# A change to a kernel

A Trainium2 kernel in Tile. Each change is traced through the code before it is run; then its result is given, and at the end why.

## The inputs

From the reference program:

~~~python
kernel_name = 'mk_adj_preln_d4_adj_512_9f3484'
~~~

The reference program's inputs, by name, type and shape:

~~~text
x: float32 [3327, 512]
adj: int32 [3327, 3327]
L0_gnn_W: float32 [8, 512, 64]
L0_gnn_a1: float32 [8, 64]
L0_gnn_a2: float32 [8, 64]
L1_gnn_W: float32 [512, 512]
L1_gnn_a_l: float32 [4, 128]
L1_gnn_a_r: float32 [4, 128]
L2_gnn_W: float32 [512, 512]
L2_gnn_a: float32 [1, 8, 128]
L3_gnn_W_self: float32 [512, 512]
L3_gnn_b_self: float32 [512]
L3_gnn_W_nb: float32 [512, 512]
L3_gnn_b_nb: float32 [512]
L3_gnn_W_comb: float32 [1024, 512]
L3_gnn_b_comb: float32 [512]
~~~

## The kernel

This version passes the check below. Parts that the changes do not touch are left out, as marked.

~~~python
from contextlib import ExitStack
import concourse.bass as bass
import concourse.tile as tile
from concourse import mybir
from concourse.masks import make_identity
from concourse._compat import with_exitstack
F32 = mybir.dt.float32
BF16 = mybir.dt.bfloat16
I32 = mybir.dt.int32
U32 = mybir.dt.uint32
FP8 = mybir.dt.float8e4
F32R = mybir.dt.float32r
# ... lines 13 to 17 left out
P = 128
# ... lines 19 to 21 left out
BIG = 2.0 ** 30
S2_MAX = 30.0
S_CLIP = 40.0
GP_ON_DVE = [(5, 12, 19), tuple(range(18, 26)), (4, 9, 14, 19, 24)]
KIND = "bssvv"
@with_exitstack
def tile_gnn(ctx: ExitStack, tc: tile.TileContext, x, adj, W0, a01, W1, al, ar, W2, a2,
             Ws, bs, Wn, bn, Wc, bc, out):
    nc = tc.nc
    N, D = x.shape
    NT = (N + P - 1) // P
    KC = D // P
    main = ctx.enter_context(ExitStack())
    def pn(t):
        return min(P, N - t * P)
    PER = 4
    chunks = [(t, min(PER, NT - t)) for t in range(0, NT, PER)]
    where = {t0 + k: (c, k) for c, (t0, n) in enumerate(chunks) for k in range(n)}
    JG = [(0, 6), (6, 6), (12, 6), (18, 4), (22, 4)]
    JM = max(n for _, n in JG)
    jwhere = {j0 + i: (g, i) for g, (j0, n) in enumerate(JG) for i in range(n)}
    heads = [8, 4, 8]
    WMAX = PER * P
    const = main.enter_context(tc.tile_pool(name="const", bufs=1))
    dram = main.enter_context(tc.tile_pool(name="scratch", bufs=1, space=DRAM))
    ps = main.enter_context(tc.tile_pool(name="ps", bufs=2, space=PSUM))
# ... lines 48 to 61 left out
    bias = const.tile([P, D], F32, name="bias")
# ... lines 63 to 68 left out
    maskd = [[dram.tile([P, nt, nj, P], FP8, name=f"mask_{c}_{g}") for g, (_, nj) in enumerate(JG)]
             for c, (_, nt) in enumerate(chunks)]
    s1d = [dram.tile([NT, H, P], F32, name=f"s1_{l}") for l, H in enumerate(heads)]
    def dims(l):
        H = heads[l]
        DA = D // H + 1
        AO = -(-(3 * DA + 1) // 8) * 8 if l != 1 else 3 * DA + 1
        return H, DA, AO, 2 * AO
    abd = []
    for l in range(3):
        H, DA, AO, HW = dims(l)
        if l == 1:
            abd.append([dram.tile([H, 2, P, nj, AO], BF16, name=f"ab{l}_{g}") if KIND[g] == "b" else
                        dram.tile([H, 2, P, nj, 2 * DA], F32, name=f"ab{l}_{g}") for g, (_, nj) in enumerate(JG)])
        else:
            abd.append([dram.tile([H, P, nj, HW], BF16, name=f"ab{l}_{g}") for g, (_, nj) in enumerate(JG)])
# ... lines 85 to 87 left out
    def x_rows(l, t):
        if l == 0:
            return x[t * P:t * P + pn(t), :]
        c, k = where[t]
        return xs[l][c][k * P:k * P + pn(t), :]
    mk = main.enter_context(tc.tile_pool(name="mk", bufs=6))
    work = main.enter_context(ExitStack())
    pre = work.enter_context(tc.tile_pool(name="pre", bufs=2))
    def transposed(src, pool, name, bufs=2, behind=None):
        tp = ps.tile([P, KC, P], F32, name="tp", bufs=2)
        for k in range(KC):
            tr = nc.tensor.transpose(tp[:, k, :], src[:, k * P:(k + 1) * P], ident)
            if k == 0 and behind:
                after(tr, behind)
        dst = pool.tile([P, KC, P], F32, name=name, bufs=bufs)
        copied.append(nc.scalar.copy(dst, tp).ins.name)
        return dst
    def after(inst, name):
        tc.add_manual_dep(inst.ins, name, mybir.DependencyInfo(mybir.DependencyClass.NoSync,
                                                               mybir.DependencyReason.SCHED_ONLY))
    stored = {}
    gone = []
    stats = []
    copied = []
    WW = D // 2 + 8
    def load_comb(i):
        wc = pre.tile([P, KC, 2 * WW], F32, name="w")
        wc = wc[:, :, :D]
        ld = nc.sync.dma_start(wc, Wc[i * D:(i + 1) * D, :].rearrange("(c p) o -> p c o", p=P))
        after(ld, stored["gate"])
        return wc
    class Fusion:
# ... lines 120 to 122 left out
        def load(self, k, behind):
            self.w[k] = pre.tile([P, D], F32, name="xt")
            after(nc.gpsimd.dma_start(self.w[k], self.w_src[k * P:(k + 1) * P, :]), behind)
        def block(self, k, behind):
            w = self.w.pop(k)
            wT = transposed(w, pre, "hT", 2, behind)
            pw = ps.tile([P, D], F32, name="mm")
            for m in range(KC):
                nc.tensor.matmul(pw, wT[:, m, :], self.wc[:, m, :], start=(m == 0), stop=(m == KC - 1))
            nc.scalar.copy(w, pw)
            nc.gpsimd.dma_start(Xd[self.i][k * P:(k + 1) * P, :], w)
        def load_biases(self):
            if self.i == 0:
                after(nc.gpsimd.dma_start(bias, bc.partition_broadcast(P)), stored["gate"])
            self.b = pre.tile([P, KC], F32, name="bv", bufs=1)
            with nc.allow_non_contiguous_dma(reason="512 values"):
                after(nc.gpsimd.dma_start(self.b, self.b_src.rearrange("(c p) -> p c", p=P)), stored["gate"])
        def biases(self, behind):
            pb = ps.tile([P, D], F32, name="mm")
            for m in range(KC):
                mm = nc.tensor.matmul(pb, self.b[:, m:m + 1].to_broadcast([P, P]), self.wc[:, m, :],
                                      start=(m == 0), stop=(m == KC - 1))
                if m == 0:
                    after(mm, behind)
            nc.vector.tensor_add(bias, bias, pb)
    def load_mask(pool, t, g):
        hooks.done += 1
        n = pn(t)
        c, k = where[t]
        j0, nj = JG[g]
        w = min(nj * P, N - j0 * P)
        at = pool.tile([P, JM * P], BF16, name="at", bufs=3)
        if n < P:
            nc.vector.memset(at, 0.0)
        elif w < nj * P:
            nc.vector.memset(at[:, w:nj * P], 0.0)
        ld = nc.gpsimd.dma_start(at[:n, :w], adj[t * P:t * P + n, j0 * P:j0 * P + w])
        if gone:
            after(ld, gone[-2] if len(gone) > 1 else stored[NT - 1])
        tp = ps.tile([P, 8, P], BF16, name="tp", bufs=2)
        for j in range(nj):
# ... lines 164 to 185 stand in the diff
                        loops.append((v[:, k, t0 + k - j0, :].bitcast(U32), dg1[:, t0 + k, :].bitcast(U32)))
            tiles.append(v)
        if self_loops != "later":
            set_loops(loops)
        return (tiles, loops) if self_loops == "later" else tiles
    def set_loops(loops, behind=None):
        for to, d in loops:
            cp = nc.gpsimd.tensor_copy(to, d)
            if behind:
                after(cp, behind)
    class Layer:
        pass
    DH = D // 8
    a_srcs = [a01, (al, ar), (a2[0, :, :DH], a2[0, :, DH:])]
    def open_layer(l):
        L = Layer()
        L.l = l
        L.to_store = []
        if l == 3:
            L.w = []
            for i in range(2):
                w = pre.tile([P, KC, 2 * WW], F32, name="w")[:, :, :D]
                after(nc.sync.dma_start(w, Xd[i].rearrange("(c p) o -> p c o", p=P)), stored["gate"])
                L.w.append(w)
            return L
        H = heads[l]
        DK = D // H
        H2 = H // 2
        w = pre.tile([P, KC, 2 * WW], F32, name="w")[:, :, :2 * (D // 2 + H)]
        L.w = w.rearrange("p c (f o) -> p c f o", f=2)
# ... lines 216 to 229 stand in the diff
                    ld = nc.sync.dma_start(dst, W[k * P:(k + 1) * P, f * (D // 2):(f + 1) * (D // 2)])
                    if l:
                        after(ld, stored["gate"])
        def fold(i, k):
            pr = pre.tile([P, 2, H2, DK], F32, name="e" if l or i else "AB", bufs=1)
            m = (nc.gpsimd if l == 0 and i else nc.vector).tensor_mul(
                pr, L.w[:, k, :, :D // 2].rearrange("p f (g o) -> p f g o", g=H2), av[i])
# ... lines 237 to 248 stand in the diff
        nc.vector.memset(L.s12, 0.0)
        return L
    def norm(xt, pool, behind=None):
        st = pre.tile([P, 6], F32, name="st", bufs=4)
        bn = nc.vector.bn_stats(st, xt)
        if behind:
            after(bn, behind)
        mv = pre.tile([P, 4], F32, name="mv", bufs=4)
        stats.append(nc.vector.bn_aggr(mv[:, 0:2], st).ins.name)
        nc.gpsimd.tensor_scalar(mv[:, 2:3], mv[:, 1:2], EPS, None, op0=ALU.add)
        nc.gpsimd.tensor_tensor(mv[:, 2:3], mv[:, 2:3], neghalf, ALU.pow)
        nc.gpsimd.tensor_scalar(mv[:, 3:4], mv[:, 0:1], mv[:, 2:3], -1.0, op0=ALU.mult, op1=ALU.mult)
        return mv
    def normed(xt, mv, pool, behind=None):
        h = pool.tile([P, D], F32, name="h", bufs=2)
        act = nc.scalar.activation(h, xt, AF.Relu, bias=mv[:, 3:4], scale=mv[:, 2:3])
        if behind:
            after(act, behind)
        return h
    def high(v):
# ... lines 269 to 271 left out
    def pieces(L, t, AB, pool, first, behind=None):
        l = L.l
        g, jj = jwhere[t]
        H, DA, AO, HW = dims(l)
        o, two = (t % 2, 2) if first else (0, 1)
        if o == 0:
            L.pt = pool.tile([P, H, 2, two, AO] if l == 1 else [P, H, two, HW], BF16, name="pt", bufs=3 if first else 2)
        pt = L.pt
        nc.gpsimd.memset(pt[:, :, :, o, 3 * DA:AO] if l == 1 else
                         pt[:, :, o].rearrange("p h (a w) -> p h a w", a=2)[..., 3 * DA:AO], 1.0)
        def dst(s, a):
            if l == 1:
                return pt[:, :, a, o, s * DA:(s + 1) * DA]
            return pt[:, :, o, a * AO + s * DA:a * AO + (s + 1) * DA]
        r = pool.tile([P, 2, H, DA], F32, name="r", bufs=2 if first else 1)
        sb = nc.vector.tensor_sub(r, AB, high(AB))
        if behind:
            after(sb, behind)
        for a in range(2):
            cp = nc.scalar.copy(dst(0, a), high(AB[:, a]))
            if behind:
                after(cp, behind)
        for a in range(2):
            nc.gpsimd.tensor_sub(dst(2, a), r[:, a], high(r[:, a]))
        for a in range(2):
            nc.scalar.copy(dst(1, a), high(r[:, a]))
        js = slice(jj + 1 - two, jj + 1)
        if o == two - 1 and l == 1:
# ... lines 300 to 305 stand in the diff
    def projected(L, t, hT, first):
        l, n = L.l, pn(t)
        H, DA, AO, HW = dims(l)
        H2 = H // 2
# ... lines 310 to 317 stand in the diff
            pws.append(pw)
        return pws
    def scaled(L, t, pws, pool, first, behind=None):
        H, DA, AO, HW = dims(L.l)
        DK, H2 = DA - 1, H // 2
        s2 = L.s12[:, 1, t, :]
        AB = pool.tile([P, 2, H, DA], F32, name="AB", bufs=2 if first else 1)
        ex = nc.scalar.activation(AB[:, 0, :, DK], s2, AF.Exp)
        if behind:
            after(ex, behind)
        nc.scalar.activation(AB[:, 1, :, DK], s2, AF.Exp, scale=SLOPE)
        for f in range(2):
            hs = slice(f * H2, (f + 1) * H2)
            nc.vector.tensor_mul(AB[:, :, hs, :DK],
                                 pws[f][:, None, :D // 2].rearrange("p a (h d) -> p a h d", h=H2).to_broadcast([P, 2, H2, DK]),
                                 AB[:, :, hs, DK:DA].to_broadcast([P, 2, H2, DK]))
        return AB
    def parts(L, t, AB, pool, first, behind=None):
        l = L.l
        g, jj = jwhere[t]
        H, DA, AO, HW = dims(l)
        H2 = H // 2
        if l == 1 and KIND[g] != "b":
            for f in range(2):
                hs = slice(f * H2, (f + 1) * H2)
                pt = pool.tile([P, H2, 2, 2, DA], F32R, name="pt", bufs=2)
                v = pt.rearrange("p h a s d -> p s a h d")
                cp = nc.scalar.copy(v[:, 0], AB[:, :, hs])
                if behind:
                    after(cp, behind)
                nc.vector.tensor_sub(v[:, 1], AB[:, :, hs], v[:, 0].bitcast(F32))
                L.to_store.append((abd[l][g][hs, :, :, jj, :].rearrange("h a p w -> p h a w"),
                                   pt.rearrange("p h a s d -> p h a (s d)").bitcast(F32)))
        else:
            pieces(L, t, AB, pool, first, behind)
        if t == JG[g][0] + JG[g][1] - 1:
            js = slice(JG[g][0], t + 1)
            nc.vector.tensor_scalar(L.ks2[:, js], L.s12[:, 1, js, :], BIG, None, op0=ALU.mult)
            nc.vector.tensor_scalar(L.ns2[:, js], L.s12[:, 1, js, :], -1.0, None, op0=ALU.mult)
    def project_last(L, t, hT, i, behind=None):
        n = pn(t)
        c, kk = where[t]
        g, jj = jwhere[t]
        pw = ps.tile([P, D], F32, name="mm")
        for k in range(KC):
            mm = nc.tensor.matmul(pw, hT[:, k, :], L.w[i][:, k, :], start=(k == 0), stop=(k == KC - 1))
            if k == 0 and behind:
                after(mm, behind)
        L.mm = mm.ins.name
        if i == 0:
            def add():
                y = pre.tile([P, D], F32, name="AB", bufs=1)
                sm = nc.vector.tensor_add(y, pw, bias)
                if behind:
                    after(sm, stats[-chunks[-1][1]])
# ... lines 373 to 376 left out
        else:
            pt = pre.tile([P, 2, D], F32R, name="pt")
            nc.scalar.copy(pt[:, 0], pw)
            nc.vector.tensor_sub(pt[:, 1], pw, pt[:, 0].bitcast(F32))
            nc.sync.dma_start(y2d[g][:, jj], pt.bitcast(F32))
    def send_s1(L, t, pool, first):
        c, k = where[t]
        t0, nt = chunks[c]
        if k + 1 < nt:
            return
        H = heads[L.l]
        tps = ps.tile([PER * H, P], F32, name="mm" if first else "tp", bufs=2)
# ... lines 389 to 392 left out
    def node_stages(L, t, get_x, pool, first=False):
# ... lines 394 to 414 left out
        if first:
            return [lambda: (q.update(x=get_x()), statistics(), relu()), turn,
                    lambda: parts(L, t, scaled(L, t, projected(L, t, q["hT"], first), pool, first), pool, first), send]
        stages = [lambda: q.update(x=get_x()), statistics, relu, turn]
        if L.l == 3:
            return stages + [lambda: project_last(L, t, q["hT"], 1), own]
        return stages + [lambda: q.update(pw=projected(L, t, q["hT"], first)),
                         lambda: q.update(AB=scaled(L, t, q["pw"], pool, first, behind())),
                         lambda: parts(L, t, q["AB"], pool, first, behind()), send]
    def close_terms(L):
        l = L.l
        H = heads[l]
        s2v = L.s12[:, 1].rearrange("p t h -> p h t")
        ex = pre.tile([P, 2 * H], F32, name="ex", bufs=1)
        nc.vector.tensor_reduce(ex[:, :H], s2v, AX.X, ALU.max)
        nc.vector.tensor_reduce(ex[:, H:], s2v, AX.X, ALU.min)
        nc.vector.tensor_scalar(ex[:, H:], ex[:, H:], -1.0, None, op0=ALU.mult)
        tp = ps.tile([2 * H, P], F32, name="tp", bufs=2)
        nc.tensor.transpose(tp, ex, ident)
        m = pre.tile([16, 1], F32, name="mx", bufs=1)
        nc.vector.tensor_reduce(m[:2 * H], tp, AX.X, ALU.max)
        dgm = pre.tile([16, 16], F32, name="dgm", bufs=1)
        nc.vector.tensor_scalar(dgm[:2 * H, :2 * H], ident[:2 * H, :2 * H], m[:2 * H], None, op0=ALU.mult)
        pM = ps.tile([P, 2 * H], F32, name="mm")
        nc.tensor.matmul(pM, ones_row[:2 * H, :], dgm[:2 * H, :2 * H], start=True, stop=True)
        M = pre.tile([P, 2 * H], F32, name="M", bufs=1)
        nc.vector.tensor_copy(M, pM)
        fl = pre.tile([1, 1], F32, name="fl", bufs=1)
        nc.vector.tensor_reduce(fl, M[0:1, :], AX.X, ALU.max)
        nc.vector.tensor_scalar(fl, fl, S2_MAX, None, op0=ALU.is_gt)
        nc.vector.tensor_max(flagf, flagf, fl)
        L.c = pre.tile([P, NT, 2, H], F32, name="cpm")
        Mb = M[:, None, :H].to_broadcast([P, NT, H])
        s1v = L.s12[:, 0]
        uv = pre.tile([P, D], F32, name="e", bufs=1)
        u, v = [uv[:, o:o + NT * H].rearrange("p (t h) -> p t h", h=H) for o in (0, D // 2)]
        nc.vector.tensor_scalar(u, Mb, SLOPE, None, op0=ALU.mult)
        nc.vector.tensor_scalar(v, s1v, 1.0 - SLOPE, None, op0=ALU.mult)
        nc.vector.tensor_sub(L.c[:, :, 0, :], v, u)
        nc.vector.scalar_tensor_tensor(L.c[:, :, 0, :], Mb, -1.0, L.c[:, :, 0, :], op0=ALU.mult, op1=ALU.min)
        nc.vector.tensor_add(v, v, Mb)
        nc.vector.tensor_max(v, v, u)
        nc.vector.tensor_scalar(L.c[:, :, 1, :], v, -1.0, None, op0=ALU.mult)
        nc.scalar.activation(L.c, L.c, AF.Exp)
    class Hooks:
        def __init__(self):
            self.masks, self.tiles, self.flying, self.small, self.done = [], [], [], [], 0
        def run(self, every, n, masks=1, steps=1):
            for st in list(self.flying):
                for _ in range(min(steps, len(st))):
                    st.pop(0)()
                if not st:
                    self.flying.remove(st)
            if self.small:
                self.small.pop(0)()
            if self.tiles and n % every == 0:
                st = self.tiles.pop(0)
                st.pop(0)()
                self.flying.append(st)
            for _ in range(masks):
                if self.masks:
                    self.masks.pop(0)()
        def drain(self):
            while self.tiles or self.flying:
                self.run(1, 0, 0)
    def real(a, g, ks, th):
        nj = JG[g][1]
        k0, k1 = ks[0], ks[-1] + 1
        t = mp.tile([P, 2, nj, P], F32R, name="ts" if KIND[g] == "s" else "tv", bufs=3 if KIND[g] == "s" else 2)
# ... lines 484 to 502 stand in the diff
            for h in range(H):
                if last and h == H - 1:
                    for k in range(nt):
                        x_last[t0 + k] = load_x(l, t0 + k, mp, "A", A_BUFS[l], behind=gone[-1])
                    fusion = close()
                    if fusion:
# ... lines 509 to 516 stand in the diff
                    for g, (_, nj) in enumerate(JG):
                        if l == 1:
                            tl = mp.tile([P, JM * 2 * DA], F32R, name="ab", bufs=7)
                            two = KIND[g] != "b"
                            w = 2 * DA if two else AO
# ... lines 522 to 557 stand in the diff
                deg = l == 0 and h == 0
                for a in range(2 if l == 1 else 1):
                    passes = [(range(k0, min(nt, k0 + 2)), range(NT)) for k0 in range(0, nt, 2)]
                    if c == 0 and h == 0 and a == 0:
                        cut = JG[-1][0]
                        passes = [(ks, range(0, cut)) for ks, _ in passes] + [(ks, range(cut, NT)) for ks, _ in passes]
                    acc = {}
                    for ks, js in passes:
                        thr = {}
                        for j in js:
                            g, jj = jwhere[j]
                            if l == 1 and KIND[g] != "b" and g not in thr:
                                thr[g] = real(a, g, ks, th)
                            for k in ks:
                                if j == 0:
                                    acc[k] = accs.tile([P, 512], F32, name="acc")
                                if g in thr:
                                    mm = nc.tensor.matmul(acc[k][:, :2 * DA], thr[g][:, k - ks[0], jj, :], ab[a][g][:, jj, :],
                                                     start=(j == 0), stop=(j == NT - 1), skip_group_check=True)
                                elif l == 1:
                                    mm = nc.tensor.matmul(acc[k][:, :3 * DA], th[a][g][:, k, jj, :], ab[a][g][:, jj, :3 * DA],
                                                     start=(j == 0), stop=(j == NT - 1), skip_group_check=True)
                                else:
                                    o = 1 if deg else 0
                                    nc.tensor.matmul(acc[k][:, :3 * DA + o], th[0][g][:, k, jj, :],
                                                     ab[0][g][:, jj, :3 * DA + o], start=(j == 0), stop=False,
                                                     skip_group_check=True)
                                    mm = nc.tensor.matmul(acc[k][:, AO:AO + 3 * DA + o], th[1][g][:, k, jj, :],
                                                     ab[0][g][:, jj, AO:AO + 3 * DA + o], start=False, stop=(j == NT - 1),
                                                     skip_group_check=True)
                            if j == JG[3][0]:
                                late = mm.ins.name
                        if l == 2 and last and h == H - 1:
                            load_y2(yp, 0, late)
                        if js[-1] != NT - 1:
                            continue
                        for k in ks:
# ... lines 595 to 600 left out
                            if deg:
                                n = pn(t0 + k)
                                nc.vector.tensor_reduce(deg2[:n, t0 + k:t0 + k + 1],
                                                        acc[k][:n, 3 * DA:AO + 3 * DA + 1:AO], AX.X, ALU.add)
                        gone.append(mm.ins.name)
                        hooks.run(1 if last else 3, hook, 2 if hook % 2 and c == 0 or hook % 3 == 0 and c else 1, 2 if last else 1)
                        hook += 1
                    if a == 0:
                        for pu, mu in flip:
                            nc.vector.tensor_tensor(pu, pu, mu, ALU.bitwise_xor)
                        if h == H - 1 and not last:
                            pending = loops
                if h == H - 1 and not last:
                    set_loops(pending, gone[-2])
# ... lines 615 to 617 left out
                nc.vector.tensor_mul(Rv, Rv, L.c[:, t0:t0 + nt, :, h:h + 1].to_broadcast([P, nt, 2, DA]))
                num = R[:, :, 0, :]
                nc.vector.tensor_add(num[:, :nt], Rv[:, :, 0, :], Rv[:, :, 1, :])
                rc = mp.tile([P, PER, 1], F32, name="rc")
                nc.vector.tensor_scalar(rc[:, :nt], num[:, :nt, DK:DA], S_MIN, None, op0=ALU.max)
                nc.vector.reciprocal(rc[:, :nt], rc[:, :nt])
                for k in range(nt):
                    nc.vector.tensor_scalar(A[k][:, h * DK:(h + 1) * DK], num[:, k, :DK], rc[:, k], None, op0=ALU.mult)
                if deg:
                    dv = slice(t0, t0 + nt)
                    nc.vector.tensor_scalar(rdeg2[:, dv], deg2[:, dv], 2.0, None, op0=ALU.max)
                    nc.vector.reciprocal(rdeg2[:, dv], rdeg2[:, dv])
                if h == H - 2 and not last:
                    while l == 0 and hooks.done < (t0 + nt + chunks[c + 1][1]) * len(JG):
                        hooks.masks.pop(0)()
                    nmasks, loops = mask_tiles(c + 1, "later") if l == 1 else (mask_tiles(c + 1), [])
            masks = nmasks
            hooks.tiles += [node_stages(N_, t0 + k, lambda t=t0 + k, a=A[k]: finish(l, t, a), pre) for k in range(nt)]
        hooks.run(1, 0, 0)
        fusion = close()
        if fusion:
            for k in range(2):
                fusion.block(k, gone[-1])
            fusion.biases(gone[-1])
        adds = run_left()
        hooks.drain()
        for add in adds:
            add()
        if fusion:
            for k in range(2, KC):
                fusion.load(k, gone[-1])
                fusion.block(k, gone[-1])
        for add in run_left():
            add()
    y2 = []
    def load_y2(pool, g, name=None):
        tl = pool.tile([P, JG[g][1], 2, D], F32R, name=f"y2_{g}", bufs=1)
        ld = nc.gpsimd.dma_start(tl.bitcast(F32), y2d[g])
        if name:
            tc.add_manual_dep(ld.ins, name, mybir.DependencyInfo(mybir.DependencyClass.Sync,
                                                                 mybir.DependencyReason.DATA))
        y2.append(tl)
    x_last = {}
    def load_x(l, t, pool, *name, behind=None):
        n = pn(t)
        xt = pool.tile([P, D], F32, name=name[0], bufs=name[1])
        if n < P:
            st = (nc.gpsimd if behind else nc.vector).memset(xt, 0.0)
# ... lines 666 to 673 stand in the diff
        xt = x_last.pop(t) if t in x_last else load_x(l, t, pre, "xt", 2)
        e = pre.tile([P, D], F32, name="e", bufs=1)
        nc.scalar.activation(e, a, AF.Relu, scale=-1.0)
        nc.scalar.activation(e, e, AF.Exp, scale=-1.0)
        nc.vector.scalar_tensor_tensor(e, e, -1.0, a, op0=ALU.add, op1=ALU.max)
        nc.gpsimd.tensor_add(xt, xt, e)
        nc.gpsimd.dma_start(x_rows(l + 1, t), xt[:n])
        return xt
    hooks = Hooks()
    def lay_out(pool, *tags):
        for name, n, dt, bufs in tags:
            pool.tile([P, n], dt, name=name, bufs=bufs)
    left = []
    def run_left():
        adds = [project() for project in left]
        left.clear()
        return adds
    rp = work.enter_context(tc.tile_pool(name="rows", bufs=1))
    lay_out(rp, ("s1b", WMAX, F32, 2))
    masking = ExitStack()
    bp = masking.enter_context(tc.tile_pool(name="pieces", bufs=1))
    lay_out(bp, ("ab", JM * 400, BF16, 7))
    ip = masking.enter_context(tc.tile_pool(name="masks", bufs=1))
    with tc.tile_pool(name="first", bufs=1) as fp:
        lay_out(fp, ("pt", 16 * 400, BF16, 3), ("AB", 1040, F32, 2), ("r", 1040, F32, 2), ("hT", D, F32, 2))
        xa = []
        def first_x(t, lead=6):
            while len(xa) < min(NT, t + lead):
                u = len(xa)
# ... lines 703 to 728 stand in the diff
            yp = main.enter_context(tc.tile_pool(name="early", bufs=1, side="right", reuse_waits="tile"))
        mp = att.enter_context(tc.tile_pool(name=f"att{l}", bufs=1, reuse_waits="tile"))
        lay_out(mp, *tags[l])
        nxt = []
        def open_next():
            nxt.extend([open_layer(l + 1), Fusion(l, load_comb(l)) if l < 2 else None])
            return nxt[0]
        def close():
            return nxt[1]
        attention(L, hooks, open_next, close)
        att.close()
        if l == 0:
            masking.close()
        L = nxt[0]
    dm = const.tile([P, 1], F32, name="dm")
    nc.vector.tensor_reduce(dm, deg2, AX.X, ALU.min)
    dt = ps.tile([1, P], F32, name="tp", bufs=2)
    nc.tensor.transpose(dt, dm, ident)
    dr = const.tile([1, 1], F32, name="dr")
    nc.vector.tensor_reduce(dr, dt, AX.X, ALU.min)
    nc.vector.tensor_scalar(dr, dr, 1.0, None, op0=ALU.is_lt)
    nc.vector.tensor_max(flagf, flagf, dr)
    work.close()
    with tc.tile_pool(name="agg", bufs=1, reuse_waits="tile") as op:
        y2n = [(f"y2_{g}", nj * 2 * D, F32R, 1) for g, (_, nj) in enumerate(JG)]
        lay_out(op, ("y1", D, F32, 3), ("xo", D, F32, 3), ("o", D, F32, 3), y2n[4], ("gap", 40 * 1024, FP8, 1),
                y2n[3], ("mf", JM * P, F32R, 6), y2n[1], y2n[2])
        rows = {}
        def own_rows(t):
            n = pn(t)
# ... lines 759 to 761 left out
            xt = op.tile([P, D], F32, name="xo", bufs=3)
            nc.sync.dma_start(xt[:n], x_rows(3, t))
            rows[t] = y1, xt
        m0 = mask_tiles(0)
        for g in range(1, len(JG)):
# ... lines 767 to 769 left out
        for c, (t0, nt) in enumerate(chunks):
            masks = m0 if c == 0 else mask_tiles(c)
            kss = [range(nt)] if c == 0 else [[k] for k in range(nt)]
            for ks in kss:
                acc = {k: accs.tile([P, 512], F32, name="acc") for k in ks}
                for g, (j0, nj) in enumerate(JG):
                    for k in ks:
                        mf = op.tile([P, JM, P], F32R, name="mf", bufs=6)
                        if g % 2:
                            nc.vector.tensor_copy(mf[:, :nj], masks[g][:, k])
                        else:
                            nc.scalar.copy(mf[:, :nj], masks[g][:, k])
                        for jj in range(nj):
                            for s in range(2):
                                nc.tensor.matmul(acc[k], mf[:, jj, :], y2[g][:, jj, s, :],
                                                 start=(j0 + jj == 0 and s == 0), stop=(j0 + jj == NT - 1 and s == 1))
                for k in ks:
                    t = t0 + k
                    n = pn(t)
                    if t not in rows:
                        own_rows(t)
                    y1, xt = rows[t]
                    o = op.tile([P, D], F32, name="o", bufs=3)
                    nc.vector.scalar_tensor_tensor(o[:n], acc[k][:n], rdeg2[:n, t:t + 1], y1[:n], op0=ALU.mult, op1=ALU.add)
                    nc.vector.scalar_tensor_tensor(o[:n], o[:n], 0.0, xt[:n], op0=ALU.max, op1=ALU.add)
# ... lines 795 to 803 left out
def general_path(ctx: ExitStack, tc: tile.TileContext, x, adj, W0, a01, W1, al, ar, W2, a2,
                 Ws, bs, Wn, bn, Wc, bc, out):
    nc = tc.nc
    N, D = x.shape
    NT = (N + P - 1) // P
    KC = D // P
    HD = 8
    DH = D // HD
    DA = DH + 1
    def pn(t):
        return min(P, N - t * P)
    per = 6
    chunks, t0 = [], 0
# ... lines 817 to 822 left out
    WMAX = max(n for _, n in chunks) * P
# ... lines 824 to 826 left out
    const = ctx.enter_context(tc.tile_pool(name="gp_const", bufs=1))
    dram = ctx.enter_context(tc.tile_pool(name="gp_scratch", bufs=1, space=DRAM))
    ps = ctx.enter_context(tc.tile_pool(name="gp_ps", bufs=2, space=PSUM))
# ... lines 830 to 843 left out
    def x_rows(l, t):
        if l == 0:
            return x[t * P:t * P + pn(t), :]
        c, k = where[t]
        return xs[l][c][k * P:k * P + pn(t), :]
    def layernorm_relu(pool, l, t):
        n = pn(t)
        xt = pool.tile([P, D], F32, name="xt", bufs=3)
        nc.sync.dma_start(xt[:n], x_rows(l, t))
        st = pool.tile([P, 6], F32, name="st")
# ... lines 854 to 863 left out
    def transposed(pool, src, n, name):
        tp = ps.tile([P, KC, P], F32, name="tp")
        for k in range(KC):
            nc.tensor.transpose(tp[:, k, :n], src[:n, k * P:(k + 1) * P], ident[:n, :n])
        dst = pool.tile([P, KC, P], F32, name=name)
# ... lines 869 to 884 left out
    def load_mask(pool, t):
        n = pn(t)
        c, k = where[t]
        cols = slice(k * P, (k + 1) * P)
        for j0 in range(0, NT, QT):
            nj = min(QT, NT - j0)
            w = min(nj * P, N - j0 * P)
            at = pool.tile([P, QT * P], BF16, name="at", bufs=3)
            if n < P:
                nc.vector.memset(at, 0.0)
            elif w < nj * P:
                nc.vector.memset(at[:, w:nj * P], 0.0)
            nc.gpsimd.dma_start(at[:n, :w], adj[t * P:t * P + n, j0 * P:j0 * P + w])
            tp = ps.tile([P, 8, P], BF16, name="tp")
            for j in range(nj):
                nc.tensor.transpose(tp[:, j, :], at[:, j * P:(j + 1) * P], identb)
            nc.vector.tensor_scalar(maskT[c][:, j0:j0 + nj, cols], tp[:, :nj, :], 0.0, None, op0=ALU.is_gt, saturate=False)
            if j0 <= t < j0 + nj:
                nc.vector.tensor_scalar(dg[0][:, t, :], tp[:, t - j0, :], 0.0, None, op0=ALU.is_gt, saturate=False)
                nc.vector.tensor_tensor(dg[1][:, t, :], tp[:, t - j0, :], negI, ALU.is_gt, saturate=False)
# ... lines 905 to 907 left out
        dp = ps.tile([P, 1], F32, name="mm")
# ... lines 909 to 919 left out
    def exact_maximum(H, pool, u):
        for c, (t0, nt) in enumerate(chunks):
            w_ = wid[c]
            cm = pool.tile([P, per, HD], F32, name="cm")
            for h in range(H):
                run = pool.tile([P, WMAX], F32, name="run", bufs=1)
# ... lines 926 to 932 left out
                for k in range(nt):
                    n = pn(t0 + k)
                    tp = ps.tile([P, P], F32, name="tp")
                    nc.tensor.transpose(tp[:n], run[:, k * P:k * P + n], ident)
                    nc.vector.tensor_reduce(cm[:n, k, h:h + 1], tp[:n], AX.X, ALU.max)
            for k in range(nt):
                n = pn(t0 + k)
                tp = ps.tile([HD, P], F32, name="tp")
# ... lines 941 to 957 left out
    def attention(l, H, w_src, a_src):
        DK = D // H
        sub = HD // H
        rows = dram.tile([H, 2, N], F32, name=f"growterms{l}")
        with tc.tile_pool(name=f"gp_pre{l}", bufs=2) as pre:
# ... lines 963 to 967 left out
            with tc.tile_pool(name=f"gp_score{l}", bufs=2) as sp:
# ... lines 969 to 975 left out
            s1 = pre.tile([HD, N], F32, name="s1", bufs=1)
            def project(lp, t, hT):
                n = pn(t)
                pw = ps.tile([P, D], F32, name="mm")
# ... lines 980 to 982 left out
                p2 = ps.tile([P, HD], F32, name="mm")
# ... lines 984 to 987 left out
                p1 = ps.tile([HD, P], F32, name="mm")
# ... lines 989 to 991 left out
            with tc.tile_pool(name=f"gp_ln{l}", bufs=2) as lp:
                held = None
                for t in range(NT):
# ... lines 995 to 997 left out
                    hT = transposed(lp, h, pn(t), "hT")
# ... lines 999 to 1006 left out
                pm = ps.tile([P, D], F32, name="mm")
# ... lines 1008 to 1011 left out
            with tc.tile_pool(name=f"gp_rows{l}", bufs=2) as rp:
                row_terms(l, H, rp, s1, rows)
        with tc.tile_pool(name=f"gp_main{l}", bufs=2) as mp:
            def normalise(c, g, acc, A):
                _, nt = chunks[c]
# ... lines 1017 to 1019 left out
                tp = ps.tile([P, nt, DA], F32, name="tp")
# ... lines 1021 to 1029 left out
            def finish(c, A):
                t0, nt = chunks[c]
                for k in range(nt):
                    t = t0 + k
                    n = pn(t)
                    xt = mp.tile([P, D], F32, name="xt")
# ... lines 1036 to 1088 left out
    gp = ctx.enter_context(tc.tile_pool(name="gp_agg", bufs=1))
    wx = [gp.tile([P, KC, D], F32, name=f"wx{i}") for i in range(2)]
    bias = gp.tile([P, D], F32, name="bias")
    with tc.tile_pool(name="gp_fuse", bufs=1) as fp:
# ... lines 1093 to 1096 left out
        for i, (w_src, b_src) in enumerate(((Ws, bs), (Wn, bn))):
# ... lines 1098 to 1101 left out
            for k in range(KC):
                wT = transposed(fp, w[:, k, :], P, "wT")
                pw = ps.tile([P, D], F32, name="mm")
# ... lines 1105 to 1107 left out
        pb = ps.tile([P, D], F32, name="mm")
# ... lines 1109 to 1114 left out
    with tc.tile_pool(name="gp_ln3", bufs=2) as lp:
# ... lines 1116 to 1122 left out
    with tc.tile_pool(name="gp_out", bufs=2) as op:
# ... lines 1124 to 1135 left out
        def dense(t, ag):
            n = pn(t)
            tp = ps.tile([P, KC, P], F32, name="tp")
# ... lines 1139 to 1142 left out
            hT = op.tile([P, KC, P], F32, name="hT")
            nc.vector.tensor_copy(hT[:, :, :n], tp[:, :, :n])
            aT = transposed(op, ag, n, "aT")
            po = ps.tile([P, D], F32, name="mm")
# ... lines 1147 to 1150 left out
            xt = op.tile([P, D], F32, name="xt")
# ... lines 1152 to 1166 left out
def kernel(**inputs):
# ... lines 1168 to 1174 left out
    for name in _INS:
        a = _np.ascontiguousarray(inputs[name])
        arrays[f"in_{name}_dram"] = a
        args.append(nc.dram_tensor(f"in_{name}_dram", a.shape, _mybir.dt.from_np(a.dtype), kind="ExternalInput").ap())
# ... lines 1179 to 1184 left out
~~~

## The check

Each version is built for the chip and then run in the instruction-level simulator with its race detector on. The run must end, and the outputs must be finite and agree with the reference within bounds. A version can fail by a data race, a semaphore race, a deadlock, NaN or inf, wrong values, a read of memory that it has not written, or a refusal by the build. The simulator fills memory that was never written with NaN and refuses most reads of bytes that still belong to an earlier tile. Tile gives a tile its slot at its first write; tiles of one tag take their slots in the order in which the code first writes them, while other ready work may be reordered; a deadlock over slots is found when the kernel is built.

## Change 1, to the kernel above

~~~diff
--- before.py
+++ after.py
@@ -164,22 +164,26 @@
             tr = nc.tensor.transpose(tp[:, j, :], at[:, j * P:(j + 1) * P], identb)
             if j == 0 and gone:
                 after(tr, gone[-1])
-        st = pool.tile([P, JM, P], FP8, name="st", bufs=3)
-        nc.vector.tensor_scalar(st[:, :nj], tp[:, :nj], 0.0, 2.0, op0=ALU.is_gt, op1=ALU.mult, saturate=False)
+        if c == 0:
+            st = masks0[g][:, k]
+        else:
+            st = pool.tile([P, JM, P], FP8, name="st", bufs=3)[:, :nj]
+        nc.vector.tensor_scalar(st, tp[:, :nj], 0.0, 2.0, op0=ALU.is_gt, op1=ALU.mult, saturate=False)
         if j0 <= t < j0 + nj:
             d = pool.tile([P, P], BF16, name="d", bufs=1)
             nc.vector.tensor_tensor(d, tp[:, t - j0, :], negI, ALU.is_gt)
             nc.vector.tensor_scalar(dg1[:, t, :], d, 2.0, None, op0=ALU.mult, saturate=False)
-        nc.sync.dma_start(maskd[c][g][:, k], st[:, :nj])
-    def mask_tiles(c, self_loops=False, early=False):
+        nc.sync.dma_start(maskd[c][g][:, k], st)
+    def mask_view(c, g):
+        nt, nj = chunks[c][1], JG[g][1]
+        m = mk.tile([P, PER * JM * P], FP8, name="m")
+        return m[:, :nt * nj * P].rearrange("p (k j i) -> p k j i", k=nt, j=nj)
+    def mask_tiles(c, self_loops=False):
         t0, nt = chunks[c]
         tiles, loops = [], []
         for g, (j0, nj) in enumerate(JG):
-            m = mk.tile([P, PER * JM * P], FP8, name="m")
-            v = m[:, :nt * nj * P].rearrange("p (k j i) -> p k j i", k=nt, j=nj)
-            ld = nc.sync.dma_start(v, maskd[c][g])
-            if early and c == 0:
-                after(ld, stored[21])
+            v = mask_view(c, g)
+            nc.sync.dma_start(v, maskd[c][g])
             if self_loops:
                 for k in range(nt):
                     if j0 <= t0 + k < j0 + nj:
@@ -216,14 +220,15 @@
         av = []
         for i in range(2):
             av.append(pre.tile([P, 2, H2, DK], F32, name="h"))
-            ld = nc.sync.dma_start(av[i].rearrange("p f h d -> p (f h) d"), a_srcs[l][i].partition_broadcast(P))
+            ld = (nc.sync if l or i == 0 else nc.scalar).dma_start(av[i].rearrange("p f h d -> p (f h) d"),
+                                                                   a_srcs[l][i].partition_broadcast(P))
             if l:
                 after(ld, stored["gate"])
         for k in range(KC):
             for f in range(2):
                 dst = L.w[:, k, f, :D // 2]
                 if l == 0:
-                    nc.sync.dma_start(dst.rearrange("p (g o) -> p g o", g=H2),
+                    (nc.scalar if f else nc.sync).dma_start(dst.rearrange("p (g o) -> p g o", g=H2),
                                       W0[f * H2:(f + 1) * H2, k * P:(k + 1) * P, :].rearrange("h p o -> p h o"))
                 else:
                     W = (W1, W2)[l - 1]
@@ -237,12 +242,7 @@
             if gone:
                 after(m, gone[-1])
             nc.vector.tensor_reduce(L.w[:, k, :, D // 2 + i * H2:D // 2 + (i + 1) * H2], pr, AX.X, ALU.add)
-        folds = [lambda i=i, k=k: fold(i, k) for i in range(2) for k in range(KC)]
-        if l:
-            hooks.small = folds
-        else:
-            for f in folds:
-                f()
+        hooks.small = [lambda i=i, k=k: fold(i, k) for k in range(KC) for i in range(2)]
         L.ks2 = pre.tile([P, NT, H], F32, name="ks2")
         L.ns2 = pre.tile([P, NT, H], F32, name="ns2")
         L.s12 = pre.tile([P, 2, NT, H], F32, name="s12", bufs=1)
@@ -300,6 +300,9 @@
             for a in range(2):
                 L.to_store.append((abd[l][g][:, a, :, js, :].rearrange("h p j w -> p h j w"), pt[:, :, a]))
         elif first and o == two - 1:
+            if g not in ahead:
+                ahead[g] = pieces_tile(L, bp, g)
+            nc.sync.dma_start(ahead[g][:, js], pt[:, 0])
             stored[t] = nc.sync.dma_start(abd[l][g][:, :, js, :].rearrange("h p j w -> p h j w"), pt).ins.name
         elif o == two - 1:
             L.to_store.append((abd[l][g][:, :, js, :].rearrange("h p j w -> p h j w"), pt))
@@ -310,8 +313,11 @@
         pws = []
         for f in range(2):
             pw = (accs if first else ps).tile([P, D // 2 + H], F32, name="acc" if first else "mm")
-            for k in range(KC):
-                L.mm = nc.tensor.matmul(pw, hT[:, k, :], L.w[:, k, f, :], start=(k == 0), stop=(k == KC - 1)).ins.name
+            cuts = [0, D // 2, D // 2 + H] if first and t < 2 else [0, D // 2 + H]
+            for o, e in zip(cuts, cuts[1:]):
+                for k in range(KC):
+                    L.mm = nc.tensor.matmul(pw[:, o:e], hT[:, k, :], L.w[:, k, f, o:e], start=(k == 0),
+                                            stop=(k == KC - 1)).ins.name
             nc.vector.tensor_scalar(L.s12[:n, :, t, f * H2:(f + 1) * H2],
                                     pw[:n, D // 2:].rearrange("p (i h) -> p i h", i=2), -S_CLIP, S_CLIP,
                                     op0=ALU.max, op1=ALU.min)
@@ -484,19 +490,42 @@
         (nc.scalar.copy if KIND[g] == "s" else nc.vector.tensor_copy)(t[:, :k1 - k0, :nj], th[a][g][:, k0:k1])
         return t
     ahead = {}
-    def load_pieces(L, pool, g, h):
+    early = {}
+    def pieces_tile(L, pool, g):
         nj = JG[g][1]
         HW = dims(L.l)[3]
         tl = pool.tile([P, JM * HW], BF16, name="ab", bufs=7)
-        v = tl[:, :nj * HW].rearrange("p (j w) -> p j w", j=nj)
-        return v, nc.sync.dma_start(v, abd[L.l][g][h])
+        return tl[:, :nj * HW].rearrange("p (j w) -> p j w", j=nj)
+    def matrices(L, nt, h, g, s1v, mask, pt, gt):
+        l = L.l
+        j0, nj = JG[g]
+        gv, pv = [t[:, :nt * nj * P].rearrange("p (k j i) -> p k j i", k=nt, j=nj) for t in (gt, pt)]
+        gu, pu = [t[:, :nt * nj * P].bitcast(U32) for t in (gt, pt)]
+        mu = mask.rearrange("p k j i -> p (k j i)").bitcast(U32)
+        def compare(jj):
+            j = j0 + jj
+            if j in GP_ON_DVE[l]:
+                nc.vector.tensor_scalar(gv[:, :, jj, :], s1v, L.ns2[:, j, h:h + 1], 2.0,
+                                        op0=ALU.is_gt, op1=ALU.mult, saturate=False)
+            else:
+                nc.scalar.activation(gv[:, :, jj, :], s1v, AF.Relu, bias=L.ks2[:, j, h:h + 1], scale=BIG,
+                                     saturate=False)
+        def split():
+            nc.vector.tensor_tensor(pu, gu, mu, ALU.bitwise_and)
+            if l != 1:
+                nc.vector.tensor_tensor(gu, pu, mu, ALU.bitwise_xor)
+        return pv, gv, (pu, mu), [lambda jj=jj: compare(jj) for jj in range(nj)] + [split]
+    def score_rows(l, t0, nt, h):
+        s1b = rp.tile([P, WMAX], F32, name="s1b", bufs=2)
+        v = s1b[:, :nt * P].rearrange("p (k i) -> p k i", k=nt)
+        nc.sync.dma_start(v, s1d[l][t0:t0 + nt, h, :].partition_broadcast(P))
+        return v
     def attention(L, hooks, open_next, close):
         l = L.l
         H, DA, AO, HW = dims(l)
         DK = DA - 1
-        masks = mask_tiles(0, l == 1, l == 0)
+        masks = mask_tiles(0, l == 1) if l else masks0
         for c, (t0, nt) in enumerate(chunks):
-            W = nt * P
             last = c + 1 == len(chunks)
             A = [mp.tile([P, D], F32, name="A", bufs=A_BUFS[l]) for _ in range(nt)]
             hook = 0
@@ -509,8 +538,7 @@
                         fusion.load_biases()
                         fusion.load(0, gone[-1])
                         fusion.load(1, gone[-1])
-                s1b = rp.tile([P, WMAX], F32, name="s1b", bufs=2)
-                nc.sync.dma_start(s1b[:, :W].rearrange("p (k i) -> p k i", k=nt), s1d[l][t0:t0 + nt, h, :].partition_broadcast(P))
+                s1v = early.pop("s1") if "s1" in early else score_rows(l, t0, nt, h)
                 ab = []
                 for a in range(2 if l == 1 else 1):
                     row = []
@@ -522,36 +550,28 @@
                             v = (tl if two else tl.bitcast(BF16))[:, :nj * w].rearrange("p (j w) -> p j w", j=nj)
                             ld = nc.sync.dma_start(v.bitcast(F32) if two else v, abd[l][g][h, a])
                         else:
-                            v, ld = ahead.pop(g) if g in ahead else load_pieces(L, mp if l else bp, g, h)
+                            if g in ahead:
+                                v = ahead.pop(g)
+                            else:
+                                v = pieces_tile(L, mp if l else bp, g)
+                                ld = nc.sync.dma_start(v, abd[l][g][h])
                         row.append(v)
                     ab.append(row)
                 if c == 0 and h == 1:
                     stored["gate"] = ld.ins.name
                     N_ = open_next()
-                s1v = s1b[:, :W].rearrange("p (k i) -> p k i", k=nt)
                 th, flip = [[], []], []
-                for g, (j0, nj) in enumerate(JG):
-                    pt = mp.tile([P, PER * JM * P], FP8, name="tht", bufs=10 if l == 1 else 7)
-                    gt = pt if l == 1 else mp.tile([P, PER * JM * P], FP8, name="gt", bufs=7)
-                    gv = gt[:, :nt * nj * P].rearrange("p (k j i) -> p k j i", k=nt, j=nj)
-                    pv = pt[:, :nt * nj * P].rearrange("p (k j i) -> p k j i", k=nt, j=nj)
-                    for jj in range(nj):
-                        j = j0 + jj
-                        if j in GP_ON_DVE[l]:
-                            nc.vector.tensor_scalar(gv[:, :, jj, :], s1v, L.ns2[:, j, h:h + 1], 2.0,
-                                                    op0=ALU.is_gt, op1=ALU.mult, saturate=False)
-                        else:
-                            nc.scalar.activation(gv[:, :, jj, :], s1v, AF.Relu, bias=L.ks2[:, j, h:h + 1], scale=BIG,
-                                                 saturate=False)
-                    flat = "p k j i -> p (k j i)"
-                    mu = masks[g].rearrange(flat).bitcast(U32)
-                    gu = gt[:, :nt * nj * P].bitcast(U32)
-                    pu = pt[:, :nt * nj * P].bitcast(U32)
-                    nc.vector.tensor_tensor(pu, gu, mu, ALU.bitwise_and)
-                    if l == 1:
-                        flip.append((pu, mu))
+                for g in range(len(JG)):
+                    if g in early:
+                        pv, gv = early.pop(g)
                     else:
-                        nc.vector.tensor_tensor(gu, pu, mu, ALU.bitwise_xor)
+                        pt = mp.tile([P, PER * JM * P], FP8, name="tht", bufs=10 if l == 1 else 7)
+                        gt = pt if l == 1 else mp.tile([P, PER * JM * P], FP8, name="gt", bufs=7)
+                        pv, gv, words, steps = matrices(L, nt, h, g, s1v, masks[g], pt, gt)
+                        for step in steps:
+                            step()
+                        if l == 1:
+                            flip.append(words)
                     th[0].append(pv)
                     th[1].append(gv)
                 R = mp.tile([P, PER, 2, DA], F32, name="R", bufs=1)
@@ -666,8 +686,8 @@
             if behind:
                 after(st, behind)
         ld = (nc.gpsimd if behind else nc.sync).dma_start(xt[:n], x_rows(l, t))
-        if behind:
-            after(ld, behind)
+        if behind or l == 0:
+            after(ld, behind or gone[0])
         return xt
     def finish(l, t, a):
         n = pn(t)
@@ -703,26 +723,45 @@
                 xt = fp.tile([P, D], F32, name="xt", bufs=7)
                 if pn(u) < P:
                     nc.vector.memset(xt, 0.0)
-                nc.sync.dma_start(xt[:pn(u)], x_rows(0, u))
+                (nc.scalar if u else nc.sync).dma_start(xt[:pn(u)], x_rows(0, u))
                 xa.append(xt)
             return xa[t]
         first_x(0, 2)
         L = open_layer(0)
-        hooks.masks = [lambda t=t, g=g: load_mask(ip, t, g) for t in range(NT) for g in range(len(JG))]
+        masks0 = [mask_view(0, g) for g in range(len(JG))]
+        order = [(t, g) for g in range(len(JG)) for t in range(PER)]
+        order += [(t, g) for t in range(PER, NT) for g in range(len(JG))]
+        hooks.masks = [lambda t=t, g=g: load_mask(ip, t, g) for t, g in order]
         hooks.tiles = [node_stages(L, t, lambda t=t: first_x(t), fp, True) for t in range(NT)]
-        n = 0
+        folds, hooks.small = hooks.small, []
+        for n in range(2):
+            hooks.run(1, 0, 0)
+        for f in folds:
+            f()
         while hooks.tiles or hooks.flying:
+            n += 1
             hooks.run(1, 0, 1 if n >= 4 and hooks.done < 20 else 0)
-            for g, (j0, nj) in enumerate(JG[:-1]):
-                if n == j0 + nj + 2:
-                    ahead[g] = load_pieces(L, bp, g, 0)
-            n += 1
+            if n == 7:
+                early["s1"] = score_rows(0, 0, PER, 0)
+            for g in range(3):
+                if n == (8, 15, 21)[g]:
+                    if g == 0:
+                        b = pre.tile([P, KC, 2 * WW], F32, name="w").rearrange("p c o -> p (c o)")
+                    else:
+                        b = pre.tile([P, 8, 1, 400], BF16, name="pt", bufs=2).rearrange("p h o w -> p (h o w)")
+                    b = b.bitcast(FP8)
+                    s = PER * JM * P
+                    pv, gv, _, steps = matrices(L, PER, 0, g, early["s1"], masks0[g], b[:, :s], b[:, s:2 * s])
+                    hooks.small += steps
+                    early[g] = pv, gv
+        while hooks.small:
+            hooks.small.pop(0)()
     A, R = [("A", D, F32, n) for n in A_BUFS], ("R", PER * 2 * 129, F32, 1)
     ab, gt, tht = ("ab", JM * 400, BF16, 7), ("gt", PER * JM * P, FP8, 7), ("tht", PER * JM * P, FP8, 7)
     tags = [[A[0], R, tht, ("gap", 15 * 1024, FP8, 1), gt],
             [A[1], ("ab", JM * 258, F32R, 7), R, ("ts", 2 * JM * P, F32R, 3), ("tv", 2 * 4 * P, F32R, 2), tht[:3] + (10,)],
             [A[2], ab, ("R", PER * 2 * 65, F32, 1), tht, gt]]
-    hooks.masks = [lambda t=t, g=g: load_mask(ip, t, g) for t in range(NT) for g in range(len(JG))][hooks.done:]
+    hooks.masks = [lambda t=t, g=g: load_mask(ip, t, g) for t, g in order[hooks.done:]]
     for l in range(3):
         att = ExitStack()
         if l == 2:
~~~

### Trace

1. The hunks in order.
   - `load_mask`: for c == 0 it writes `masks0[g][:, k]` instead of an `st` tile; later chunks keep `st`. `mask_view` allocates from pool `mk`, tag "m", 6 slots. `early` leaves `mask_tiles`.
   - `open_layer`: some loads move to the scalar queue. Folds go k-major and always into `hooks.small`.
   - `pieces`: a second DMA writes `pt[:, 0]` into `ahead[g]` (pool `bp`, tag "ab", 7 slots).
   - `projected`: for t < 2 the matmul splits into columns 0:256 and 256:264 of one bank.
   - `pieces_tile`, `matrices`, `score_rows`, `early`: refactoring, plus prebuilt matrices.
   - `attention`: takes `masks0`, `early` and `ahead`.
   - `load_x`: adds an ordering edge at l == 0.
   - First phase: mask order, folds after two runs, early matrices in tags "w" and "pt" of `pre`.

2. Counts. `JG` covers 26 tiles, so NT = 26. `chunks` has six groups of 4 and one of 2. D = 512 and KC = 4. For l = 0, H = 8, DA = 65, AO = 200, HW = 400.

3. Are all slices of `masks0[g]` written before they are read? `order` starts g-major over t = 0..3, 20 entries. `for n in range(2)` leaves n = 1, and the loop begins with `n += 1`, so n equals the run index. Masks run for n = 4..23: g0 at 4..7, g1 at 8..11, g2 at 12..15, g3 at 16..19, g4 at 20..23. The early matrices are queued at n = 8, 15 and 21, after their masks. The loop lasts until tile 25 sends at n = 28, so all 20 are done. `load_mask` writes [P, nj, P] for each k, and k = 0..3 fills the view.

4. Are the score terms ready? Tile t runs stage 0 at run t, turn at t+1, parts at t+2 and send at t+3. `ks2` and `ns2` for g0 (last tile 5) are written at n = 7, for g1 (tile 11) at 13, for g2 (tile 17) at 19. The compares are queued at 8, 15 and 21. `send_s1` for chunk 0 fires at t = 3, n = 6, and `score_rows` runs at n = 7. The DRAM tile dependency orders store and load. Every writer is traced before its reader.

5. Does `hooks.small` empty in time? g0 has 6 compares and 1 split, popped at n = 9..15. g1 takes 16..22, g2 begins at 23, and `while hooks.small` finishes it. The layer-0 folds were taken out by `folds, hooks.small = hooks.small, []`. They run after run 1, while `projected` for t = 0 comes at run 2. Folded columns therefore exist before any matmul that reads them.

6. Do the early buffers fit? s = 4*6*128 = 3072 bytes, two halves 6144. A "w" tile has 4*2*264*4 = 8448 bytes; a "pt" tile has 8*400*2 = 6400. Both hold 6144. Offset 3072 is a multiple of 4, so `bitcast(U32)` is aligned. The shapes and `bufs=2` equal those that `pre` already serves for these tags (later `pieces` uses [P, 8, 1, 400]), so the tags do not grow.

7. Slot cycle on "w" (2 slots)? The first writes are `L.w` of layer 0, then early[0]. The third is layer 1's weights, traced at c = 0, h = 1; layer 0's `L.w` is released by the last first-phase projection. The fourth is `load_comb(0)`, which needs early[0], released by head 0's matmuls. Its gate is a head-1 load of `ab`, waiting for head-0 matmuls and for first-phase stores to `abd`. No edge returns. "pt": early[1] and early[2] take both slots and are freed by head 0; the next users are layer-1 node tiles, added after chunk 0. No cycle.

8. Tag "m": five of six slots go to `masks0`, first written in g order. `mask_tiles(1)` is traced at h = 6 of chunk 0 and its later tiles wait for head 7's ands and xors, which do not depend on them. The hooks pull t = 4..7 from the t-major remainder, with `hooks.done < 40` as a guard, so the chunk-1 masks are stored first. `order[hooks.done:]` with done = 20 resumes correctly.

9. `ahead[g]`: pairs complete at odd t, every group starts even, and js = (jj-1, jj+1). The destination [P, 2, 400] bf16 matches `pt[:, 0]` [P, 2, 400] bf16, so HWDGE has no cast. After t = 25 every pair of all five groups is present, and it is the head-0 content that `abd` receives. Head 1 takes slots 6 and 7, then waits for head 0's releases. At h = 1 `ahead` is empty, so `ld` is bound when `stored["gate"] = ld.ins.name` runs.

10. Split matmul. Does the second start damage columns 0:256? Their chain over k = 0..3 ends before the second begins. The Trainium skill on PSUM says that `first_mm` clears bits over the bank, not data. Nothing accumulates into 0:256 afterwards, so the values stay. The second chain adds over its own 8 columns with its first matmul starting. The output is 264 fp32, inside one bank. Sound.

11. `matrices` argument order: the signature ends `mask, pt, gt`, and the call passes `b[:, :s], b[:, s:2 * s]`. The and goes to `pu`, the xor to `gu`, and it returns `pv, gv`, stored as `early[g] = pv, gv` and appended to `th[0]`, `th[1]`. This matches the removed code. `early` is popped at l = 0, c = 0, h = 0 only. For l == 1, `gt = pt`, the xor is skipped and `flip` receives (pu, mu).

12. Head 0 then uses `s1v` from `early` for g3 and g4; its "s1b" slot is one of two and head 1 takes the other. The mask tiles of layer 0 carry no self loops, as before with `l == 1` false. Layer 1 reloads from `maskd[0]`, still stored by `nc.sync.dma_start(maskd[c][g][:, k], st)`.

13. `load_x` at l == 0: `gone[0]` must exist. Its callers are `finish`, whose tiles are queued after chunk 0, and the last-chunk prefetch. Both come after the first append. The edge points to an earlier PE instruction, so no cycle forms.

14. Scalar-queue DMAs are plain copies; the Trainium skill's DMA page places plain transfers on SP or ACT. `first_x` on that queue loads tile t+5 into the slot of t-2, whose relu was traced three runs earlier. No self-wait arises.

15. Folds for l > 0: eight lambdas, one per run, from c = 0, h = 1. Each run pops one, and heads 1..H-1 of chunk 0 give at least two passes each. With H = 4 in layer 1 at `open_layer(2)`, passes are doubled by a in range(2), giving 12, above 8. Both `av` tiles hold "h" until then, and node tiles that need "h" come after chunk 0. It closes.

16. Removed local `W = nt * P`: the printed lines of `attention` no longer use it. The few left-out lines there cannot be checked.

17. Weighing: no fault was found. The riskiest new access is the early compare and split in borrowed "w" and "pt" slots, closed by the 6144-byte fit and by release after head 0, before the gated loads need the space. The forecast is that the version runs and agrees with the reference.

Verdict before the run: it passes the check (chance of passing: 85 in 100).

### Result

The version passed the check.

## Why change 1 passed

A near version read memory that it had not written, or went out of bounds:

~~~text
RuntimeError: Attempt to read data for sbuf tensor pt_1572 (id: 247) accessed memory that's uninitialized
~~~

From that version to this one:

~~~diff
--- before.py
+++ after.py
@@ -742,8 +742,8 @@
             n += 1
             hooks.run(1, 0, 1 if n >= 4 and hooks.done < 20 else 0)
-            if n == 8:
+            if n == 7:
                 early["s1"] = score_rows(0, 0, PER, 0)
             for g in range(3):
-                if n == (9, 16, 23)[g]:
+                if n == (8, 15, 21)[g]:
                     if g == 0:
                         b = pre.tile([P, KC, 2 * WW], F32, name="w").rearrange("p c o -> p (c o)")
@@ -752,6 +752,9 @@
                     b = b.bitcast(FP8)
                     s = PER * JM * P
-                    pv, gv, _, hooks.small = matrices(L, PER, 0, g, early["s1"], masks0[g], b[:, :s], b[:, s:2 * s])
+                    pv, gv, _, steps = matrices(L, PER, 0, g, early["s1"], masks0[g], b[:, :s], b[:, s:2 * s])
+                    hooks.small += steps
                     early[g] = pv, gv
+        while hooks.small:
+            hooks.small.pop(0)()
     A, R = [("A", D, F32, n) for n in A_BUFS], ("R", PER * 2 * 129, F32, 1)
     ab, gt, tht = ("ab", JM * 400, BF16, 7), ("gt", PER * JM * P, FP8, 7), ("tht", PER * JM * P, FP8, 7)
~~~

The fragile place is the list of deferred steps that fill the borrowed `pt` tile for `early[2]`. `matrices` returns seven steps for a group of six, six compares and one split, and `hooks.run` pops one per run. Tile 25 sends at n = 28, where the loop ends.

In the near version g2 is queued at n = 23, so the runs at 24 to 28 pop five steps. The last compare and the split remain. The split alone writes `pv`, through `pu`. Head 0 takes `early[2]` as filled, and its matmuls over that group are traced before the next `hooks.run`. The message's uninitialized read of `pt_1572` is that tile, likely by a matmul; the message does not name the reader.

Here g2 is queued at n = 21. The g1 step still waiting is kept by `hooks.small += steps` and popped at 22. Six g2 steps follow at 23 to 28, and `while hooks.small:` issues the split before `attention` starts. The earlier start with `+=` but without the `while` would still miss g2's split. A plain assignment at 21 would drop g1's split.

The rule comes from the message and the task's check: the bytes that a matmul multiplies must be written before it reads them. Tile can order only accesses that the code has traced.

On a chip. No chip run of this version is shown, and a pass in the simulator leaves that open.

The trace in hindsight. The forecast was right. Step 5 decided it: g0 is popped at 9 to 15, g1 at 16 to 22, g2 from 23, and the `while` finishes the rest. Step 17 credits the slot fit and release rather than that drain, though step 5 has it.

One false step: 14, "traced three runs earlier". `first_x(t)` runs at run t, and the relu of tile t-2 stands in its first stage at run t-2, so it is two runs earlier. The conclusion is unaffected.

Step 16 rested on left-out lines for the removed `W`; the pass settles that. It also settles the slot-cycle doubts of steps 7 and 8 for the build, and the split matmul of step 10 in the simulator only.

To carry over. When work is deferred to a list popped once per loop trip, count the steps queued against the trips left, and check that leftovers are neither overwritten nor still pending when the first reader is traced.
